# A change to a kernel

A Trainium2 kernel in raw Bass. Each change is traced through the code before it is run; then its result is given, and at the end why.

## The inputs

From the reference program:

~~~python
kernel_name = 'mk_flamingo_gated_d1_seqx_r8_a8e2fe'
~~~

The reference program's inputs, by name, type and shape:

~~~text
x: float32 [4, 256, 256]
ctx_2048: float32 [4, 256, 256]
g_xattn: float32 [1]
g_ffn: float32 [1]
L0_xattn_ln_w: float32 [256]
L0_xattn_ln_b: float32 [256]
L0_xattn_wq: float32 [2048, 256]
L0_xattn_wq_scale: float32 []
L0_xattn_q_in_scale: float32 [256]
L0_xattn_wqx: float32 [2048, 256]
L0_xattn_wqx_scale: float32 []
L0_xattn_qx_in_scale: float32 [256]
L0_xattn_wk: float32 [1024, 256]
L0_xattn_wk_scale: float32 []
L0_xattn_k_in_scale: float32 [256]
L0_xattn_wv: float32 [1024, 256]
L0_xattn_wv_scale: float32 []
L0_xattn_v_in_scale: float32 [256]
L0_xattn_w_kv_x: float32 [2048, 256]
L0_xattn_qln_w: float32 [128]
L0_xattn_qln_b: float32 [128]
L0_xattn_kln_w: float32 [128]
L0_xattn_kln_b: float32 [128]
L0_xattn_qxln_w: float32 [128]
L0_xattn_qxln_b: float32 [128]
L0_xattn_kxln_w: float32 [128]
L0_xattn_kxln_b: float32 [128]
L0_xattn_wproj: float32 [256, 4096]
L0_xattn_proj_w_scale: float32 []
L0_xattn_proj_in_scale: float32 []
L0_xattn_proj_smooth: float32 [4096]
L0_ffn_gate_w: float32 [64, 256]
L0_ffn_gate_up_proj: float32 [64, 256, 192]
L0_ffn_down_proj: float32 [64, 96, 256]
L0_ffn_shared_gate_w: float32 [192, 256]
L0_ffn_shared_up_w: float32 [192, 256]
L0_ffn_shared_down_w: float32 [256, 192]
~~~

## The kernel

This version passes the check below. Parts that the changes do not touch are left out, as marked.

~~~python
import concourse.bass as bass
from concourse import mybir
from contextlib import ExitStack
def flamingo_kernel(nc: bass.Bass, t: dict, out: bass.AP):
    F32 = mybir.dt.float32
    F32R = mybir.dt.float32r
    BF16 = mybir.dt.bfloat16
    U16 = mybir.dt.uint16
    ALU = mybir.AluOpType
    ACT = mybir.ActivationFunctionType
    AX = mybir.AxisListType
    P = 128
    NB, SEQ, H = t["x"].shape
    D = t["L0_xattn_qln_w"].shape[0]
    G = t["L0_xattn_wk"].shape[0] // D
    HPG = t["L0_xattn_wq"].shape[0] // D // G
    T = NB * SEQ
    NT = T // P
# ... lines 19 to 23 left out
    I = I2 // 2
# ... lines 25 to 29 left out
    VRING = 5
    XW = H + E + 2
    FP8_MAX = 448.0
    SM_SCALE = float(D) ** -0.5
    assert (NB, SEQ, H, D, G, HPG) == (4, 256, 256, 128, 8, 2)
    SCALARS = ["L0_xattn_wq_scale", "L0_xattn_wk_scale", "L0_xattn_wv_scale", "L0_xattn_wqx_scale",
               "L0_xattn_proj_in_scale", "L0_xattn_proj_w_scale", "g_xattn", "g_ffn"]
    ctx = ExitStack()
    attn_mem = ExitStack()
    with ctx:
        def sb(name, shape, dt=F32, of=attn_mem):
            return of.enter_context(nc.sbuf_tensor(name, shape, dt))
        def sem(name):
            return ctx.enter_context(nc.semaphore(name))
# ... lines 44 to 49 stand in the diff
        gate_raw = w_raw[0:E, 0, :]
        shared_raw = w_raw[0:SI // 2, 1:5, :]
        sdown_raw = w_raw[:, 5:7, 0:SI]
        w_up_a = sb("w_up_a", [P, 2, 2, HC, I2], of=ctx)
        w_down_a = sb("w_down_a", [I, 2, 2, H], of=ctx)
        wq0_raw = w_up_a[:, :, :, :, :].rearrange("p u e c j -> p (u e c j)")[:, 0:4 * H].rearrange(
            "p (r h) -> p r h", h=H)
# ... lines 57 to 63 stand in the diff
        rvec = sb("rvec", [P, 52])
        wscale = sb("wscale", [P, 4, HC])
        LNW, LNB, INS, QW, KW, SMO = 0, 2, 4, 12, 16, 20
        acc = sb("acc", [P, NT, H])
        yT = acc[:, :, :].rearrange("p (b c) h -> p b c h", b=NB)
        wkvT = sb("wkvT", [P, 2, HC, NTYPE, 4 * P], F32R)
        wqT = sb("wqT", [P, 2, 2, HC, 4 * P], F32R)
        wpT = sb("wpT", [P, 2, 2, NTYPE * HPG, H], F32R)
        ss = sb("ss", [P, 12])
        var8 = sb("var8", [P, 12])
        rstd = sb("rstd", [P, 12])
        q_tok = sb("q_tok", [P, TPB, 4 * D])
        k_tok = sb("k_tok", [P, TPB, 4 * D])
        qk_f = sb("qk_f", [P, 2, 512])
        qT = sb("qT", [P, 2, NTYPE, HPG, SEQ], F32R)
        kT = sb("kT", [P, 2, NTYPE, 2, SEQ], F32R)
        v_sb = sb("v_sb", [P, VRING, NTYPE, 2, D])
        negmax = sb("negmax", [P, 4, TPB])
        psum_row = sb("psum_row", [P, 4, TPB])
        rsum = psum_row
        p_sb = sb("p_sb", [P, 4, TPB, SEQ])
        pT_sb = sb("pT_sb", [P, NTYPE, HPG, TPB, SEQ])
        y2_bf = sb("y2_bf", [P, 2, NTYPE, HPG * SEQ], BF16)
        y_bf, yc_bf = y2_bf[:, 0, :, :], y2_bf[:, 1, :, :]
        mg_bf = sb("mg_bf", [P, NTYPE, HPG * SEQ], BF16)
        catq = sb("catq", [P, 2, NTYPE * HPG, SEQ], F32R)
        ctx_raw = p_sb[:, :, :, :].rearrange("p a b c -> p (a b) c")
        h_sb = pT_sb[:, :, :, :, :].rearrange("p a b c d -> p (a b c) d")
        stat = q_tok[:, 0, 0:6 * NT].rearrange("p (n k) -> p n k", k=6)
        mv = q_tok[:, 0, 6 * NT:8 * NT].rearrange("p (n k) -> p n k", k=2)
        rs8 = q_tok[:, 0, 8 * NT:9 * NT]
        q_y = [wp_raw[:, :, :, :].rearrange("p a b c -> p (a b c)").bitcast(BF16).rearrange("p (i k) -> p i k", k=SEQ),
               v_sb[:, 3:5, :, :, :].rearrange("p a b c d -> p (a b c d)").bitcast(BF16)
               .rearrange("p (i k) -> p i k", k=SEQ)]
        q_mg = [qk_f[:, :, :].rearrange("p a b -> p (a b)").bitcast(BF16).rearrange("p (i k) -> p i k", k=SEQ),
                y2_bf[:, :, :, :].rearrange("p i a b -> p (i a b)").rearrange("p (i k) -> p i k", k=SEQ)]
        proj_ps = attn_mem.enter_context(nc.psum_tensor("proj_ps", [P, 2, 512], F32))
        s_ps = attn_mem.enter_context(nc.psum_tensor("s_ps", [P, 2, TPB, SEQ], F32))
        pT_ps = attn_mem.enter_context(nc.psum_tensor("pT_ps", [P, 2, TPB, SEQ], F32))
        aux_ps = attn_mem.enter_context(nc.psum_tensor("aux_ps", [P, 2, 512], F32))
        attn_mem.close()
# ... lines 105 to 113 stand in the diff
        lrec = sm("lrec", [P, NT])
        hxT = sm("hxT", [P, HC, T])
        w_up_b = sm("w_up_b", [P, 2, 2, HC, I2])
        w_down_b = sm("w_down_b", [I, 2, 2, H])
        w_up = [w_up_a[:, 0], w_up_a[:, 1], w_up_b[:, 0], w_up_b[:, 1]]
        w_down = [w_down_a[:, 0], w_down_a[:, 1], w_down_b[:, 0], w_down_b[:, 1]]
        sguT = sm("sguT", [P, HC, 2 * SI])
        sdT = sm("sdT", [SI // 2, 2, H])
        sg_act = sm("sg_act", [P, 2, SI])
        s_up = sm("s_up", [P, 2, SI])
        s_act = sm("s_act", [P, 2, SI])
        s_actT = sm("s_actT", [SI // 2, 2, 2, P])
        lsh = sm("lsh", [P, NT, E])
        lexp = sm("lexp", [P, NT, E])
        top8 = sm("top8", [P, NT, 8])
        marked = sm("marked", [P, NT, E + 2])
        mask = sm("mask", [P, NT, E])
# ... lines 131 to 149 left out
        out_ps = ctx.enter_context(nc.psum_tensor("out_ps", [P, NT, H], F32))
        work_ps = ctx.enter_context(nc.psum_tensor("work_ps", [P, 4, 512], F32))
# ... lines 152 to 178 left out
        aux_filled = sem("aux_filled")
        aux_free = [sem("aux_free0"), sem("aux_free1")]
# ... lines 181 to 187 left out
        qk_normed = sem("qk_normed")
        qk_hi_ready = {x: sem(f"qk_hi_ready_{x}") for x in ("TQ", "TX", "TKs", "TKx")}
        qk_lo_ready = {x: sem(f"qk_lo_ready_{x}") for x in ("TQ", "TX", "TKs", "TKx")}
# ... lines 191 to 200 left out
        gate_ready = sem("gate_ready")
# ... lines 202 to 247 left out
        NSUB = G * NB
        NU = NSUB // 2
        MAXLAG = 2
        KV_ORDER = [(0, 0), (1, 0), (0, 1), (1, 1)]
        class Sub:
            def __init__(self, a):
                self.a, self.n, self.gi = a, a // 2, a % 2
                self.b, self.j = self.n % NB, self.n // NB
                self.g = 2 * self.j + self.gi
                self.m = 4 * a
        def sub(a):
            return Sub(a) if 0 <= a < NSUB else None
        def kv_at(i):
            n, t = (i + 1) // 2, 1 - i % 2
            return (n, t) if n < NU else None
        def kv_seq(n, t):
            return 0 if (n, t) == (0, 0) else 4 * n + 2 * t - 1
        def q_seq(a):
            return min(2 * a + 2, 2 * NSUB - 1)
        def weight_fills(i, slot):
            j, at = i // 8, i % 8
            nxt = j + 1 < G // 2
            if at == 6 and nxt:
# ... lines 271 to 278 stand in the diff
            for i in range(NSUB + MAXLAG):
                s0, s1, s2 = sub(i), sub(i - 1), sub(i - 2)
                names += [("TX", s1.a)] if s1 else []
                names += weight_fills(i, 1)
                names += [("Vx", s2.a)] if s2 else []
# ... lines 284 to 293 stand in the diff
            def __init__(self, *name):
                i = FILL_AT[name]
                self.bank, self.filled, self.free, self.drained = i % 2, i + 1, i // 2, i // 2 + 1
        def wait(eng, s, value):
            if not (isinstance(value, int) and value <= 0):
                eng.wait_ge(s, value)
        def pair_slots(it, kind):
            for u in range(RING + (kind == "last")):
                yield (it * RING + u, u % RING, not (kind == "first" and u == 0), u < RING,
                       not (kind == "last" and u >= RING - 1))
        NIT = NPAIR // RING
        F_BANK = [0, 1, 0, 0, 0]
        LN_STEPS = [(0, 0, 0), (0, 0, 1), (1, 0, 0), (0, 1, 0), (1, 0, 1), (0, 1, 1), (1, 1, 0), (0, 0, 2), (1, 1, 1),
                    (0, 0, 3), (1, 0, 2), (0, 1, 2), (1, 0, 3), (0, 1, 3), (1, 1, 2), (1, 1, 3)]
        LN_STATS = [(i, b) for scale, i, b in LN_STEPS if not scale]
        block = ctx.enter_context(nc.Block())
        def qk_parts(x):
            if x in ("TKs", "TKx"):
# ... lines 312 to 315 left out
        def _(sp):
# ... lines 317 to 330 left out
            def load_kv(j, x):
                a, b = ((("L0_xattn_wk", 0), ("L0_xattn_wv", 0)), (("L0_xattn_w_kv_x", 0), ("L0_xattn_w_kv_x", G * D)))[x]
# ... lines 333 to 337 left out
            def load_wp(g):
                for ty in range(NTYPE):
                    sp.dma_start(wp_raw[:, :, ty, :],
                                 t["L0_xattn_wproj"][:, bass.ds(g * (HPG * D) + ty * G * HPG * D, HPG * D)]
# ... lines 342 to 353 left out
            for i, name in enumerate(SCALARS):
                sp.dma_start(scal[:, i:i + 1], t[name].partition_broadcast(P)).then_inc(scal_loaded, 16)
            sp.wait_ge(aux_filled, Fill("KV", 1, 1, 0).filled)
            load_wq(1, w_raw[:, 4:8, :], w_loaded[1])
            load_kv(1, 0)
            sp.wait_ge(aux_filled, Fill("WQ", 1, 0).filled)
# ... lines 360 to 363 left out
            for j in range(G // 2):
                if j > 0:
                    sp.wait_ge(aux_filled, Fill("KV", 1, 0, j).filled)
                    load_wq(2 * j, w_raw[:, 0:4, :], w_loaded[0])
                    sp.wait_ge(aux_filled, Fill("KV", 1, 1, j).filled)
                    load_wq(2 * j + 1, w_raw[:, 4:8, :], w_loaded[1])
                    if j + 1 < G // 2:
                        sp.wait_ge(aux_filled, Fill("WQ", 1, 2 * j).filled)
                        load_kv(j + 1, 0)
                sp.wait_ge(aux_filled, Fill("WQ", 1, 2 * j + 1).filled)
                if j + 1 < G // 2:
# ... lines 375 to 382 left out
                sp.wait_ge(aux_filled, Fill("WP", 1, 2 * j).filled)
                load_wp(2 * j + 1)
                sp.wait_ge(aux_filled, Fill("WP", 1, 2 * j + 1).filled)
                if j + 1 < G // 2:
                    load_wp(2 * j + 2)
            sp.wait_ge(qk_normed, 2 * NSUB)
# ... lines 389 to 400 left out
            for n in range(0, NT, 2):
                sp.wait_ge(x2_ready, n + 2)
                sp.dma_start(out_v[:, n:n + 2, :], x_sb[:, n:n + 2, :]).then_inc(out_stored, 16)
            sp.wait_ge(out_stored, 16 * (NT // 2))
        @block.gpsimd
        def _(pool):
            nc.gpsimd.memset(vec_rows[:, :], 0.0).then_inc(rows_clear, 1)
            nc.gpsimd.memset(ident[:, :], 0.0).then_inc(memset_done, 1)
            nc.gpsimd.memset(center[:, :], -1.0 / D).then_inc(memset_done, 1)
            nc.gpsimd.memset(minus_half[:, :], -0.5).then_inc(memset_done, 1)
            pool.wait_ge(memset_done, 3)
            for m, fill in ((ident, 1.0), (center, 1.0 - 1.0 / D)):
# ... lines 413 to 428 left out
            def rstd_of(seq, last, w):
                at = slice(0, 4) if w == 4 else slice(4, 12)
                pool.wait_ge(ss_ready, seq + 1)
                pool.sem_inc(pool_turn, 1)
                nc.gpsimd.tensor_scalar(var8[:, at], ss[:, at], 1.0 / D, EPS, ALU.mult, ALU.add
                                        ).then_inc(pool_chain, 1)
                pool.wait_ge(pool_chain, seq + 1)
                wait(pool, qk_normed, last + 1)
                nc.gpsimd.tensor_tensor(rstd[:, at], var8[:, at], minus_half[:, 0:w], ALU.pow
# ... lines 438 to 442 left out
            def p_norm(s, r):
                pool.wait_ge(rsum_ready, s.m + (r + 1))
                pool.sem_inc(pool_turn, 1)
                for st in range(TPB):
                    ins = nc.gpsimd.tensor_scalar(p_sb[:, r, st, :], p_sb[:, r, st, :], rsum[:, r, st:st + 1], 1.0,
                                                  ALU.mult, ALU.mult)
                ins.then_inc(p_ready, 1)
            def round_cat(s, ty):
# ... lines 451 to 454 left out
                nc.gpsimd.tensor_tensor(catq[:, s.gi, ty * HPG:(ty + 1) * HPG, :].rearrange("p a b -> p (a b)"),
                                        yc_bf[:, ty, :], mg_bf[:, ty, :], ALU.subtract).then_inc(catq_ready, 1)
            def f_pow(b):
                pool.wait_ge(f_var_ready, b + 1)
                nt = slice(TPB * b, TPB * (b + 1))
                nc.gpsimd.tensor_tensor(f_rstd[:, nt], f_mv[:, nt, 1], minus_half[:, 0:TPB], ALU.pow
                                        ).then_inc(f_rstd_ready, 1)
            rstd_kv(0, 0)
            quant_sub(1)
            for i in range(NSUB + MAXLAG):
                s0, s1, s2, kv = sub(i), sub(i - 1), sub(i - 2), kv_at(i)
                if i == NSUB + 1:
                    f_pow(2)
                if s2:
                    round_cat(s2, 0)
                if kv:
                    rstd_kv(*kv)
                if i == 0:
                    quant_sub(2)
                if s1:
                    p_norm(s1, 0)
                    p_norm(s1, 1)
                if s2:
                    round_cat(s2, 1)
                if s0:
                    rstd_q(s0)
                if i == 0:
                    quant_sub(3)
# ... lines 483 to 491 stand in the diff
            nc.gpsimd.memset(zero_row[:, :], 0.0).then_inc(f_const_ready, 1)
            nc.gpsimd.iota(from_end[:, :], pattern=[[-1, T]], base=T, channel_multiplier=0,
                           allow_small_or_imprecise_dtypes=True).then_inc(f_const_ready, 1)
            nc.gpsimd.memset(pick[:, :, :], 0.0).then_inc(f_const_clear, 1)
            pool.wait_ge(f_const_clear, 1)
            nc.gpsimd.affine_select(out=pick[:, :, :], in_=pick[:, :, :], compare_op=ALU.not_equal, fill=1.0,
                                    base=0, pattern=[[-1, 2], [-2, NPAIR]], channel_multiplier=1
                                    ).then_inc(f_const_ready, 1)
            nc.gpsimd.iota(iota_t[:, :], pattern=[[1, T]], base=0, channel_multiplier=0,
                           allow_small_or_imprecise_dtypes=True).then_inc(f_const_ready, 1)
            def shared_mult(n):
                pool.wait_ge(shared_silu_ready, n + 1)
                wait(pool, shared_T_filled, n - 1)
                nc.gpsimd.tensor_tensor(s_act[:, n % 2, :], s_up[:, n % 2, :], sg_act[:, n % 2, :],
                                        ALU.mult).then_inc(shared_act_ready, 1)
            for n in range(NT):
# ... lines 508 to 531 left out
        def _(act):
# ... lines 533 to 552 left out
            def kv_hi(c, x, j):
                f = Fill("KV", c, x, j)
# ... lines 555 to 558 left out
                src = aux_ps[:, f.bank, :]
# ... lines 560 to 565 left out
            def wq_hi(c, g):
                f = Fill("WQ", c, g)
# ... lines 568 to 571 left out
                src = aux_ps[:, f.bank, :]
# ... lines 573 to 587 left out
            nc.scalar.activation(gate[:, 0:1], scal[:, 6:7], ACT.Tanh).then_inc(gate_ready, 1)
            nc.scalar.activation(gate[:, 2:3], scal[:, 7:8], ACT.Tanh).then_inc(gate_ready, 1)
            def wp_hi(ty, g):
                f = Fill("WP", ty, g)
                act.wait_ge(aux_filled, f.filled)
                nc.scalar.activation(wpT[:, g % 2, 0, 2 * ty:2 * ty + 2, :].rearrange("p a b -> p (a b)"),
                                     aux_ps[:, f.bank, :], ACT.Copy).then_inc(wphi_ready, 1)
            def weights_hi(i, slot):
                for kind, a, *at in weight_fills(i, slot):
                    {"KV": kv_hi, "WQ": wq_hi, "WP": wp_hi}[kind](a, *at)
# ... lines 598 to 609 left out
            def evac_v(n, t):
                at = 2 * n + t
                if at == 3:
                    act.wait_ge(xq_ready, NB)
                if at >= VRING:
                    act.wait_ge(aux_filled, Fill("Vx", 2 * ((at - VRING) // 2) + 1).filled)
                nc.scalar.activation(v_sb[:, at % VRING, :, :, :].rearrange("p y g d -> p y (g d)"),
                                     proj_ps[:, :, 2 * D:4 * D], ACT.Copy).then_inc(v_ready, 1)
            def evac_Tq(s, ty):
                f = Fill("TX" if ty else "TQ", s.a)
# ... lines 620 to 624 left out
                nc.scalar.activation(qk_f[:, 0, :], aux_ps[:, f.bank, :],
                                     ACT.Identity, scale=vec[:, w:w + 1], bias=vec[:, w + 1:w + 2]
                                     ).then_inc(aux_free[f.bank], 1)
            def evac_Tk(n, ty):
                f = Fill("TKx" if ty else "TKs", n)
# ... lines 630 to 632 left out
                wait(act, qk_lo_ready["TKx" if ty == 0 else "TKs"], n + ty)
                w = KW + 2 * ty
                nc.scalar.activation(qk_f[:, 1, :], aux_ps[:, f.bank, :],
                                     ACT.Identity, scale=vec[:, w:w + 1], bias=vec[:, w + 1:w + 2]
                                     ).then_inc(aux_free[f.bank], 1)
            def q_hi(s, ty):
                x = "TX" if ty else "TQ"
                f = Fill(x, s.a)
                act.wait_ge(aux_free[f.bank], f.drained)
# ... lines 642 to 644 left out
            def k_hi(n, ty):
                x = "TKx" if ty else "TKs"
                f = Fill(x, n)
                act.wait_ge(aux_free[f.bank], f.drained)
# ... lines 649 to 659 left out
            def y_of(s, ty):
                f = Fill("Vx" if ty else "Vs", s.a)
# ... lines 662 to 665 left out
                for h in range(HPG):
                    at = SMO + (ty * G + s.g) * HPG + h
                    ins = nc.scalar.activation(y_bf[:, ty, h * SEQ:(h + 1) * SEQ],
                                               aux_ps[:, f.bank, h * SEQ:(h + 1) * SEQ], ACT.Copy,
                                               scale=rvec[:, at:at + 1])
                ins.then_inc(aux_free[f.bank], 1)
# ... lines 672 to 691 left out
            for i in range(NSUB + MAXLAG):
                s0, s1, s2, kv = sub(i), sub(i - 1), sub(i - 2), kv_at(i)
                if s1 and s1.gi == 0:
# ... lines 695 to 709 left out
                if s2:
                    y_of(s2, 1)
                weights_hi(i, 2)
                if s0:
                    squares_q(s0)
                weights_hi(i, 3)
                if s0 and s0.gi == 0:
                    evac_Tk(s0.n, 0)
                    k_hi(s0.n, 0)
                if s1:
                    exps(s1, 2)
                    exps(s1, 3)
                    y_of(s1, 0)
                if s0:
                    evac_Tq(s0, 0)
# ... lines 725 to 731 stand in the diff
            act.wait_ge(x1_ready, NT)
            for i, (dst, src) in enumerate((
                    (sguT[:, 0, :], work_ps[:, 1, 0:2 * SI]), (sguT[:, 1, :], work_ps[:, 2, 0:2 * SI]),
                    (sdT[:, :, :].rearrange("p a h -> p (a h)"), work_ps[0:SI // 2, 3, :]))):
                act.wait_ge(prep_filled, i + 1)
                nc.scalar.activation(dst, src, ACT.Copy).then_inc(prep_ready, 1)
                if i == 1:
                    act.wait_ge(lsh_ready, 1)
                    nc.scalar.activation(lexp[:, 0:NT - TPB, :], lsh[:, 0:NT - TPB, :], ACT.Exp).then_inc(lexp_ready, 1)
            evac_fT(4)
            act.wait_ge(lsh_ready, 2)
            nc.scalar.activation(lexp[:, NT - TPB:, :], lsh[:, NT - TPB:, :], ACT.Exp).then_inc(lexp_ready, 1)
            for n in range(NT):
# ... lines 745 to 751 left out
            shared_T(NT - 1)
# ... lines 753 to 779 left out
        def _(dve):
            chain = [0]
            def link(ins):
                chain[0] += 1
                ins.then_inc(dve_chain, 1)
                dve.wait_ge(dve_chain, chain[0])
            def ln_step(scale, i, b):
                src = (x_sb, h_sb)[i]
                tiles = range(TPB * b, TPB * (b + 1))
                if scale:
                    dve.wait_ge(rstd8_ready, LN_STATS.index((i, b)) + 1)
                    for n in tiles:
                        ins = nc.vector.tensor_scalar(h_sb[:, n, :], src[:, n, :], mv[:, n, 0:1], rs8[:, n:n + 1],
                                                      ALU.subtract, ALU.mult)
                    ins.then_inc(h_ready, 1)
                else:
# ... lines 796 to 801 left out
                    link(ins)
                    for n in tiles:
                        ins = nc.vector.bn_aggr(mv[:, n, :], stat[:, n, :])
                    link(ins)
                    nt = slice(TPB * b, TPB * (b + 1))
                    nc.vector.tensor_scalar_add(mv[:, nt, 1], mv[:, nt, 1], EPS).then_inc(var8_ready, 1)
            def vectors():
                dve.wait_ge(vec_filled, 1)
                link(nc.vector.tensor_copy(vec[:, :], proj_ps[:, 0, 0:52]))
                link(nc.vector.tensor_scalar(vec[:, QW:QW + 4], vec[:, QW:QW + 4], SM_SCALE, None, ALU.mult))
                nc.vector.reciprocal(rvec[:, INS:INS + 8], vec[:, INS:INS + 8])
                nc.vector.reciprocal(rvec[:, SMO:SMO + 32], vec[:, SMO:SMO + 32]).then_inc(vec_ready, 1)
            def weight_scales():
                dve.wait_ge(scal_loaded, 16 * len(SCALARS))
                for i in range(4):
                    ins = nc.vector.tensor_scalar(wscale[:, i, :], vec[:, INS + 2 * i:INS + 2 * i + 2],
                                                  scal[:, i:i + 1], None, ALU.mult)
                ins.then_inc(wscale_ready, 1)
            def quant(b):
# ... lines 821 to 823 left out
                link(nc.vector.tensor_scalar(y, y, FP8_MAX, -FP8_MAX, ALU.min, ALU.max))
                link(nc.vector.tensor_scalar(mg.bitcast(U16), y.bitcast(U16), 0x7F80, None, ALU.bitwise_and))
                link(nc.vector.tensor_scalar(mg, mg, 2.0 ** -6, 24.0, ALU.max, ALU.mult))
# ... lines 827 to 832 left out
            W_COUNT = {name: i + 1 for i, name in enumerate(n for n in all_fills() if n[0] in ("KV", "WQ"))}
            WP_COUNT = {name: i + 1 for i, name in enumerate(n for n in all_fills() if n[0] == "WP")}
            def kv_lo(c, x, j):
                f = Fill("KV", c, x, j)
                hi = wkvT[:, 0, c, x, :].bitcast(F32)
                lo = wkvT[:, 1, c, x, :]
                src = aux_ps[:, f.bank, :]
                dve.wait_ge(whi_ready, W_COUNT["KV", c, x, j])
                if x == 0:
                    for a, ty in ((0, 1), (256, 2)):
                        ins = nc.vector.scalar_tensor_tensor(lo[:, a:a + 256], src[:, a:a + 256], wscale[:, ty, c:c + 1],
                                                             hi[:, a:a + 256], ALU.mult, ALU.subtract)
                else:
                    ins = nc.vector.tensor_tensor(lo, src, hi, ALU.subtract)
                ins.then_inc(aux_free[f.bank], 1)
            def wq_lo(c, g):
                f = Fill("WQ", c, g)
                hi = wqT[:, g % 2, 0, c, :].bitcast(F32)
                lo = wqT[:, g % 2, 1, c, :]
                src = aux_ps[:, f.bank, :]
                dve.wait_ge(whi_ready, W_COUNT["WQ", c, g])
                for a, ty in ((0, 0), (256, 3)):
                    ins = nc.vector.scalar_tensor_tensor(lo[:, a:a + 256], src[:, a:a + 256], wscale[:, ty, c:c + 1],
                                                         hi[:, a:a + 256], ALU.mult, ALU.subtract)
                ins.then_inc(aux_free[f.bank], 1)
# ... lines 858 to 873 left out
            def wp_lo(ty, g):
                f = Fill("WP", ty, g)
                dve.wait_ge(wphi_ready, WP_COUNT["WP", ty, g])
                blk = slice(2 * ty, 2 * ty + 2)
                nc.vector.tensor_tensor(wpT[:, g % 2, 1, blk, :].rearrange("p a b -> p (a b)"),
                                        aux_ps[:, f.bank, :],
                                        wpT[:, g % 2, 0, blk, :].rearrange("p a b -> p (a b)").bitcast(F32),
                                        ALU.subtract).then_inc(aux_free[f.bank], 1)
            def weights_lo(i, slot):
                for kind, a, *at in weight_fills(i, slot):
                    {"KV": kv_lo, "WQ": wq_lo, "WP": wp_lo}[kind](a, *at)
# ... lines 885 to 888 left out
            def scaled_kv(n, t):
                dve.wait_ge(rstd_ready, kv_seq(n, t) + 1)
                dve.wait_ge(v_ready, 2 * n + t + 1)
                if n > 0:
                    dve.wait_ge(aux_filled, Fill("TKx", n - 1).filled)
                nc.vector.tensor_tensor(
# ... lines 895 to 897 left out
                    ALU.mult).then_inc(qk_normed, 1)
            def scaled_q(s):
                dve.wait_ge(rstd_ready, q_seq(s.a) + 1)
                if s.a > 0:
                    dve.wait_ge(aux_filled, Fill("TX", s.a - 1).filled)
                nc.vector.tensor_tensor(
# ... lines 904 to 906 left out
                    ALU.mult).then_inc(qk_normed, 1)
            def qk_lo(n, x):
                dve.wait_ge(qk_hi_ready[x], n + 1)
                full, (hi, lo) = qk_parts(x)
                nc.vector.tensor_tensor(lo, full, hi.bitcast(F32), ALU.subtract).then_inc(qk_lo_ready[x], 1)
# ... lines 912 to 918 left out
            def evac_pT(s, r):
                dve.wait_ge(pT_filled, s.m + (r + 1))
                if s.a > 0:
                    dve.wait_ge(aux_filled, Fill("Vs" if r < 2 else "Vx", s.a - 1).filled)
                nc.vector.tensor_copy(pT_sb[:, r // 2, r % 2, :, :], pT_ps[:, r % 2, :, :]).then_inc(pT_ready, 1)
            def magic(s, ty):
                f = Fill("Vx" if ty else "Vs", s.a)
                dve.wait_ge(aux_free[f.bank], f.drained)
# ... lines 927 to 933 left out
                nc.vector.tensor_scalar(mg_bf[:, ty, :], mg_bf[:, ty, :], 2.0 ** -6, 24.0, ALU.max, ALU.mult
                                        ).then_inc(magic_ready, 1)
            def add_acc(s):
                f = Fill("O", s.a)
                dve.wait_ge(aux_filled, f.filled)
                dst = acc[:, TPB * s.b:TPB * (s.b + 1), :].rearrange("p a b -> p (a b)")
                if s.g == 0:
                    ins = nc.vector.tensor_copy(dst, aux_ps[:, f.bank, :])
                else:
                    ins = nc.vector.tensor_tensor(dst, aux_ps[:, f.bank, :], dst, ALU.add)
                ins.then_inc(aux_free[f.bank], 1)
            def wait_sum(b):
                f = Fill("O", NSUB - 2 * NB + 2 * b + 1)
                dve.wait_ge(aux_free[f.bank], f.drained)
            def x1_stats(b):
                tiles = range(TPB * b, TPB * (b + 1))
                for n in tiles:
                    nc.vector.scalar_tensor_tensor(x_sb[:, n, :], acc[:, n, :], gate[:, 1:2], x_sb[:, n, :],
                                                   ALU.mult, ALU.add).then_inc(x1_ready, 1)
                dve.wait_ge(x1_ready, TPB * (b + 1))
                for n in tiles:
                    ins = nc.vector.bn_stats(f_stat[:, n, :], x_sb[:, n, :])
                link(ins)
                for n in tiles:
                    ins = nc.vector.bn_aggr(f_mv[:, n, :], f_stat[:, n, :])
                link(ins)
                nt = slice(TPB * b, TPB * (b + 1))
                nc.vector.tensor_scalar_add(f_mv[:, nt, 1], f_mv[:, nt, 1], EPS).then_inc(f_var_ready, 1)
            def x1_norm(b):
                dve.wait_ge(f_rstd_ready, b + 1)
                for n in range(TPB * b, TPB * (b + 1)):
                    ins = nc.vector.tensor_scalar(xs[:, n, 0:H], x_sb[:, n, :], f_mv[:, n, 0:1], f_rstd[:, n:n + 1],
                                                  ALU.subtract, ALU.mult)
                ins.then_inc(hx_ready, 1)
            sums(0, 4)
            quant(1)
            scaled_kv(0, 0)
            wq_lo(0, 0)
            wq_lo(1, 0)
# ... lines 973 to 985 stand in the diff
                    quant(2)
                if s1:
                    maxes(s1, 0)
                weights_lo(i, 1)
                if s1:
                    maxes(s1, 1)
                    qk_lo(s1.a, "TX")
                    recip(s1, 0)
                if kv:
                    scaled_kv(*kv)
                if s1:
                    recip(s1, 1)
# ... lines 998 to 1007 stand in the diff
                    evac_pT(s1, 0)
                if s0:
                    sums(q_seq(s0.a), 8)
                if i == 0:
                    quant(3)
# ... lines 1013 to 1030 stand in the diff
                    qk_lo(s0.a, "TQ")
                if s0 and s0.gi == 0:
# ... lines 1033 to 1042 stand in the diff
            def logits_less_max(i, lo, hi):
                dve.wait_ge(logits_done, NB - 1 + i)
                link(nc.vector.tensor_reduce(nlmax[:, lo:hi], logits[:, lo:hi, :], AX.X, ALU.max, negate=True))
                nc.vector.tensor_tensor(lsh[:, lo:hi, :], logits[:, lo:hi, :],
                                        nlmax[:, lo:hi].unsqueeze(2).to_broadcast([P, hi - lo, E]), ALU.add
                                        ).then_inc(lsh_ready, 1)
            def choose(i, lo, hi):
                dve.wait_ge(lexp_ready, i + 1)
                link(nc.vector.tensor_reduce(lsum[:, lo:hi], lexp[:, lo:hi, :], AX.X, ALU.add))
                link(nc.vector.reciprocal(lrec[:, lo:hi], lsum[:, lo:hi]))
                nc.vector.tensor_tensor(scores_v[:, lo:hi, :], lexp[:, lo:hi, :],
                                        lrec[:, lo:hi].unsqueeze(2).to_broadcast([P, hi - lo, E]), ALU.mult
                                        ).then_inc(scores_ready, 1)
                dve.wait_ge(scores_ready, i + 1)
                for n in range(lo, hi):
                    ins = nc.vector.max(top8[:, n, :], scores_v[:, n, :])
                link(ins)
                link(nc.vector.memset(top8[:, lo:hi, K:8], -1.0))
# ... lines 1061 to 1063 left out
                link(ins)
# ... lines 1065 to 1067 left out
            x1_stats(NB - 1)
            logits_less_max(0, *early)
            x1_norm(NB - 1)
# ... lines 1071 to 1074 left out
            for i in range(2):
                dve.wait_ge(maskT_filled, i + 1)
                part = slice(i * 512, (i + 1) * 512)
                nc.vector.tensor_tensor(rank[:, part], work_ps[0:E, 0, :], from_end[:, part], ALU.mult
                                        ).then_inc(rank_ready, 1)
            dve.wait_ge(rank_ready, 2)
            for r in range(CAP // 8):
                link(nc.vector.max(firsts[:, 8 * r:8 * r + 8], rank[:, :]))
                if r < CAP // 8 - 1:
                    link(nc.vector.match_replace(rank[:, :], firsts[:, 8 * r:8 * r + 8], rank[:, :], 0.0))
            nc.vector.tensor_scalar(tok[:, :], firsts[:, :], -1.0, float(T), ALU.mult, ALU.add).then_inc(tok_ready, 1)
# ... lines 1086 to 1090 left out
            def take_scores(it, i, u):
                dve.wait_ge(gx_loaded[u], it * 16 + 16)
                for e in range(2):
                    half = slice(e * CAP, (e + 1) * CAP)
                    ins = nc.vector.tensor_scalar(w_slot[half, u % 2:u % 2 + 1],
                                                  gx[half, u, :][:, bass.ds(i * 2 + (H + e), 1)],
                                                  1.0, None, ALU.mult)
                ins.then_inc(w_slot_ready, 1)
            def eo_lo(i, u):
                dve.wait_ge(eo_hi_ready, i + 1)
                nc.vector.scalar_tensor_tensor(eo[:, 1, :], work_ps[:, 3, 0:H], w_slot[:, u % 2:u % 2 + 1],
                                               eo[:, 0, :].bitcast(F32), ALU.mult, ALU.subtract).then_inc(eo_ready, 1)
# ... lines 1103 to 1106 left out
            def gated(i):
                dve.wait_ge(silu_ready, i + 1)
                wait(dve, hidT_filled, i)
                nc.vector.tensor_tensor(hid[:, :], work_ps[:, 1, I:2 * I], silu_g[:, :], ALU.mult
# ... lines 1111 to 1128 left out
            dve.wait_ge(gate_ready, 2)
            dve.wait_ge(combined, NPAIR)
            for n in range(NT):
                nc.vector.scalar_tensor_tensor(x_sb[:, n, :], out_ps[:, n, :], gate[:, 2:3], x_sb[:, n, :],
                                               ALU.mult, ALU.add).then_inc(x2_ready, 1)
        @block.tensor
        def _(pe):
# ... lines 1136 to 1151 left out
            def center_or_turn(dst, blocks, c, centered):
                for j in range(4):
                    blk = blocks[:, j, c * P:(c + 1) * P]
                    if j < centered:
                        ins = nc.tensor.matmul(dst[:, j * P:(j + 1) * P], blk, center[:, :], start=True, stop=True)
# ... lines 1157 to 1159 left out
            def fill_kv(c, x, j):
                f = Fill("KV", c, x, j)
                pe.wait_ge(w_loaded[x], 64 * j + 32 if x == 1 or j == 0 else 64 * j)
                wait(pe, aux_free[f.bank], f.free)
                center_or_turn(aux_ps[:, f.bank, :], w_raw[:, 4 * x:4 * x + 4, :], c, 2)
            def fill_wq(c, g):
                f = Fill("WQ", c, g)
# ... lines 1167 to 1170 left out
                wait(pe, aux_free[f.bank], f.free)
                center_or_turn(aux_ps[:, f.bank, :], wq0_raw if g == 0 else w_raw[:, 4 * (g % 2):4 * (g % 2) + 4, :],
# ... lines 1173 to 1183 left out
            def wait_drained(*names):
                for bank in range(2):
                    last = max((Fill(*n).drained for n in names if Fill(*n).bank == bank), default=0)
                    wait(pe, aux_free[bank], last)
            def project_kv(n, t):
# ... lines 1189 to 1194 left out
                wait(pe, qk_normed, seq)
# ... lines 1196 to 1211 left out
            def project_q(s):
                seq = q_seq(s.a)
                if s.b == 0:
                    wait_drained(("WQ", 0, s.g), ("WQ", 1, s.g))
                wait(pe, qk_normed, seq)
                wait(pe, v_ready, min(s.a + 2, 2 * NU))
                for t in range(TPB):
                    for x in range(2):
                        for c in range(HC):
                            for part in range(2):
                                ins = nc.tensor.matmul(proj_ps[:, t, x * 256:(x + 1) * 256],
                                                       xq[:, s.b, 3 * x, c, t * P:(t + 1) * P],
                                                       wqT[:, s.gi, part, c, x * 256:(x + 1) * 256],
                                                       start=(c == 0 and part == 0), stop=(c == HC - 1 and part == 1))
                ins.then_inc(proj_done, 1)
            def fill_Tq(s, ty):
                f = Fill("TX" if ty else "TQ", s.a)
                pe.wait_ge(qk_normed, q_seq(s.a) + 1)
                pe_free(f)
                for h in range(HPG):
                    for t in range(TPB):
                        at = (2 * ty + h) * D
                        ins = nc.tensor.transpose(aux_ps[:, f.bank, h * SEQ + t * P:h * SEQ + (t + 1) * P],
                                                  q_tok[:, t, at:at + D], ident[:, :])
                ins.then_inc(aux_filled, 1)
            def fill_Tk(n, ty):
                f = Fill("TKx" if ty else "TKs", n)
                pe.wait_ge(qk_normed, kv_seq(n, 1) + 1)
                pe_free(f)
                for gi in range(2):
                    for t in range(TPB):
                        at = (2 * ty + gi) * D
                        ins = nc.tensor.transpose(aux_ps[:, f.bank, gi * SEQ + t * P:gi * SEQ + (t + 1) * P],
                                                  k_tok[:, t, at:at + D], ident[:, :])
                ins.then_inc(aux_filled, 1)
            def pe_free(f):
                wait(pe, aux_free[f.bank], f.free)
            def scores(s, k):
                ty, h = k // 2, k % 2
                pe.wait_ge(qk_lo_ready["TKx" if ty else "TKs"], s.n + 1)
# ... lines 1252 to 1255 left out
                for st in range(TPB):
                    for i, (a, b) in enumerate(((0, 0), (0, 1), (1, 0))):
                        ins = nc.tensor.matmul(s_ps[:, k % 2, st, :], qT[:, a, ty, h, st * P:(st + 1) * P],
                                               kT[:, b, ty, s.gi, :], start=(i == 0), stop=(i == 2))
# ... lines 1260 to 1268 left out
            def fill_pv(s, ty):
                f = Fill("Vx" if ty else "Vs", s.a)
                pe_free(f)
                pe.wait_ge(pT_ready, s.m + 2 * (ty + 1))
                for tt in range(TPB):
                    ins = nc.tensor.matmul(aux_ps[:, f.bank, :], v_sb[:, (2 * s.n + tt) % VRING, ty, s.gi, :],
                                           pT_sb[:, ty, :, tt, :], start=(tt == 0), stop=(tt == TPB - 1))
                ins.then_inc(aux_filled, 1)
            def fill_op(s):
                f = Fill("O", s.a)
                if s.b == 0:
                    wait_drained(("WP", 0, s.g), ("WP", 1, s.g))
                pe_free(f)
                pe.wait_ge(catq_ready, s.a * 4 + 4)
                for tt in range(TPB):
                    for blk in range(NTYPE * HPG):
                        for part in range(2):
                            ins = nc.tensor.matmul(aux_ps[:, f.bank, tt * H:(tt + 1) * H],
                                                   catq[:, s.gi, blk, tt * P:(tt + 1) * P],
                                                   wpT[:, s.gi, part, blk, :],
                                                   start=(blk == 0 and part == 0),
                                                   stop=(blk == NTYPE * HPG - 1 and part == 1))
                ins.then_inc(aux_filled, 1)
            def fill_wp(ty, g):
                f = Fill("WP", ty, g)
                pe.wait_ge(wp_loaded, g * 32 + 32)
                pe_free(f)
                for h in range(HPG):
                    for o in range(2):
                        ins = nc.tensor.transpose(aux_ps[:, f.bank, h * H + o * P:h * H + (o + 1) * P],
                                                  wp_raw[:, o, ty, h * D:(h + 1) * D], ident[:, :])
                ins.then_inc(aux_filled, 1)
            def fill_weights(i, slot):
                for kind, a, *at in weight_fills(i, slot):
                    {"KV": fill_kv, "WQ": fill_wq, "WP": fill_wp}[kind](a, *at)
            def fill_fT(i):
                if i == 0:
                    pe.wait_ge(raw_loaded, 16 * 4)
                    pe.wait_ge(qk_normed, 2 * NSUB)
                    pe.wait_ge(v_ready, 2 * NU)
                    for c in range(HC):
                        ins = nc.tensor.transpose(proj_ps[:, 0, c * E:(c + 1) * E], gate_raw[:, c * P:(c + 1) * P],
                                                  ident[0:E, 0:E])
                else:
                    pe.wait_ge(hx_ready, i)
                    if i >= 2:
                        pe.wait_ge(fT_ready, {2: 1, 3: 3, 4: 4}[i])
                    for c in range(HC):
                        for tt in range(TPB):
                            ins = nc.tensor.transpose(proj_ps[:, F_BANK[i], c * SEQ + tt * P:c * SEQ + (tt + 1) * P],
                                                      xs[:, TPB * (i - 1) + tt, c * P:(c + 1) * P], ident[:, :])
                ins.then_inc(fT_filled, 1)
            def router_logits(b):
                pe.wait_ge(fT_ready, b + 2)
                for n in range(TPB * b, TPB * (b + 1)):
                    for c in range(HC):
                        ins = nc.tensor.matmul(proj_ps[:, 1, n * E:(n + 1) * E], hxT[:, c, n * P:(n + 1) * P],
                                               gateT[:, c, :], start=(c == 0), stop=(c == HC - 1))
                ins.then_inc(logits_done, 1)
# ... lines 1328 to 1332 left out
            for i in range(NSUB + MAXLAG):
                s0, s1, s2, kv = sub(i), sub(i - 1), sub(i - 2), kv_at(i)
                if kv:
                    project_kv(*kv)
                if s2:
                    fill_pT(s2, 3)
                if s1:
                    fill_Tq(s1, 1)
                fill_weights(i, 1)
                if s1:
                    scores(s1, 0)
                    scores(s1, 1)
                if s2:
                    fill_pv(s2, 1)
                fill_weights(i, 2)
                if s1:
                    scores(s1, 2)
                if s0:
                    project_q(s0)
                if s1:
                    fill_pT(s1, 0)
                    fill_pT(s1, 1)
# ... lines 1355 to 1368 stand in the diff
                    fill_Tq(s0, 0)
                if s1:
                    fill_pT(s1, 2)
                if s0 and s0.gi == 0:
# ... lines 1373 to 1382 stand in the diff
                    ins = nc.tensor.transpose(work_ps[:, 1 + c, a * (SI // 2):(a + 1) * (SI // 2)],
                                              shared_raw[:, a, c * P:(c + 1) * P], ident[0:SI // 2, 0:SI // 2])
                ins.then_inc(prep_filled, 1)
            for a in range(2):
                for o in range(HC):
                    ins = nc.tensor.transpose(work_ps[0:SI // 2, 3, a * H + o * P:a * H + (o + 1) * P],
                                              sdown_raw[:, o, a * (SI // 2):(a + 1) * (SI // 2)], ident[:, :])
            ins.then_inc(prep_filled, 1)
            fill_fT(4)
            router_logits(NB - 1)
            def shared_up(n):
                pe.wait_ge(prep_ready, 2 + n % 2)
                wait(pe, shared_silu_ready, n - 1)
# ... lines 1396 to 1419 left out
            for n in range(NT):
                shared_transpose(n)
                if n + 2 < NT:
# ... lines 1423 to 1447 left out
            def combine(u, part):
                for n in range(NT):
# ... lines 1450 to 1505 left out
~~~

## The check

Each version is built for the chip and then run in the instruction-level simulator with its race detector on. The run must end, and the outputs must be finite and agree with the reference within bounds. A version can fail by a data race, a semaphore race, a deadlock, NaN or inf, wrong values, a read of memory that it has not written, or a refusal by the build. The simulator fills memory that was never written with NaN and refuses most reads of bytes that still belong to an earlier tile.

## Change 1, to the kernel above

~~~diff
--- before.py
+++ after.py
@@ -44,6 +44,10 @@
         ident = sb("ident", [P, P], of=ctx)
         minus_half = sb("minus_half", [P, 16], of=ctx)
         scal = sb("scal", [P, 8], of=ctx)
+        center = sb("center", [P, P], of=ctx)
+        f_stat = center[:, 0:6 * NT].rearrange("p (n k) -> p n k", k=6)
+        f_mv = center[:, 6 * NT:8 * NT].rearrange("p (n k) -> p n k", k=2)
+        f_rstd = center[:, 8 * NT:9 * NT]
         gate = sb("gate", [P, 4], of=ctx)
         x_sb = sb("x_sb", [P, NT, H], of=ctx)
         w_raw = sb("w_raw", [P, 8, H], of=ctx)
@@ -57,7 +61,6 @@
         wp_raw = sb("wp_raw", [P, 2, NTYPE, HPG * D])
         xq = sb("xq", [P, NB, 4, HC, SEQ], F32R)
         ctxT = sb("ctxT", [P, 2, HC, T], F32R)
-        center = sb("center", [P, P])
         sq = sb("sq", [P, 8 * D])
         vec_rows = sq[:, 0:P]
         vec = sb("vec", [P, 52])
@@ -105,9 +108,6 @@
         def sm(name, shape, dt=F32):
             return sb(name, shape, dt, of=ctx)
         xs = sm("xs", [P, NT, XW])
-        f_stat = sm("f_stat", [P, NT, 6])
-        f_mv = sm("f_mv", [P, NT, 2])
-        f_rstd = sm("f_rstd", [P, NT])
         gateT = sm("gateT", [P, HC, E])
         nlmax = sm("nlmax", [P, NT])
         lsum = sm("lsum", [P, NT])
@@ -271,8 +271,8 @@
                 return [("KV", c, x, j + 1) for c, x in {1: KV_ORDER[0:1], 2: KV_ORDER[1:3], 3: KV_ORDER[3:4]}[slot]]
             if at == 7 and nxt:
                 return {2: [("WQ", 0, 2 * j + 2)], 3: [("WQ", 1, 2 * j + 2)]}.get(slot, [])
-            if j < G // 2 and at in (0, 1, 3) and slot < 3:
-                return [{0: ("WQ", slot - 1, 2 * j + 1), 1: ("WP", slot - 1, 2 * j), 3: ("WP", slot - 1, 2 * j + 1)}[at]]
+            if j < G // 2 and at in (0, 2, 3) and slot < 3:
+                return [{0: ("WQ", slot - 1, 2 * j + 1), 2: ("WP", slot - 1, 2 * j), 3: ("WP", slot - 1, 2 * j + 1)}[at]]
             return []
         def all_fills():
             names = [("KV", c, x, 0) for c, x in KV_ORDER] + [("WQ", 0, 0), ("WQ", 1, 0)]
@@ -284,10 +284,11 @@
                 names += weight_fills(i, 2)
                 names += weight_fills(i, 3)
                 names += [("TKs", s0.n)] if s0 and s0.gi == 0 else []
-                names += [("O", s2.a)] if s2 else []
+                names += [("O", i - 3)] if i >= 3 else []
                 names += [("Vs", s1.a)] if s1 else []
                 names += [("TQ", s0.a)] if s0 else []
                 names += [("TKx", s0.n)] if s0 and s0.gi == 0 else []
+            names += [("O", NSUB - 1)]
             return names
         FILL_AT = {name: i for i, name in enumerate(all_fills())}
         class Fill:
@@ -483,9 +484,12 @@
                 if s1:
                     p_norm(s1, 2)
                     p_norm(s1, 3)
+                if i == NSUB - 3:
+                    f_pow(0)
+                if i == NSUB - 1:
+                    f_pow(1)
                 if i == NSUB:
-                    f_pow(0)
-                    f_pow(1)
+                    pool.wait_ge(qk_normed, 2 * NSUB)
                     nc.gpsimd.memset(xs[:, :, H + E:], -1.0).then_inc(fillers_ready, 1)
             f_pow(NB - 1)
             pool.wait_ge(x1_ready, NT)
@@ -725,7 +729,6 @@
                     q_hi(s0, 0)
                 if i == NSUB:
                     evac_fT(0)
-                if i == NSUB + 1:
                     evac_fT(1)
                     evac_fT(2)
             evac_fT(3)
@@ -973,13 +976,7 @@
             for i in range(NSUB + MAXLAG):
                 s0, s1, s2, kv = sub(i), sub(i - 1), sub(i - 2), kv_at(i)
                 if i == NSUB + 1:
-                    x1_norm(1)
-                if i == NSUB:
-                    dve.wait_ge(gate_ready, 1)
-                    link(nc.vector.tensor_scalar(gate[:, 1:2], gate[:, 0:1], scal[:, 4:5], scal[:, 5:6],
-                                                 ALU.mult, ALU.mult))
-                    wait_sum(0)
-                    x1_stats(0)
+                    x1_norm(2)
                 if kv:
                     sums(kv_seq(*kv), 4)
                 if i == 0:
@@ -998,10 +995,8 @@
                 if s2:
                     magic(s2, 1)
                 if i == NSUB:
-                    wait_sum(1)
-                    x1_stats(1)
-                if i == NSUB + 1:
-                    x1_norm(2)
+                    x1_norm(0)
+                    x1_norm(1)
                 weights_lo(i, 2)
                 if s1:
                     maxes(s1, 2)
@@ -1013,18 +1008,18 @@
                 if s1:
                     evac_pT(s1, 1)
                 weights_lo(i, 3)
+                if i >= 3:
+                    add_acc(sub(i - 3))
                 if s1:
                     maxes(s1, 3)
-                if s0 and s0.gi == 0:
-                    qk_lo(s0.n, "TKs")
-                if s2:
-                    add_acc(s2)
-                if s1:
                     recip(s1, 2)
                 if s0:
                     scaled_q(s0)
                 if s1:
                     recip(s1, 3)
+                if s0 and s0.gi == 0:
+                    qk_lo(s0.n, "TKs")
+                if s1:
                     evac_pT(s1, 2)
                     magic(s1, 0)
                 if s0:
@@ -1033,10 +1028,14 @@
                     qk_lo(s0.n, "TKx")
                 if s1:
                     evac_pT(s1, 3)
-                if i == NSUB:
-                    wait_sum(2)
-                    x1_stats(2)
-                    x1_norm(0)
+                if i == NSUB - 4:
+                    dve.wait_ge(gate_ready, 1)
+                    link(nc.vector.tensor_scalar(gate[:, 1:2], gate[:, 0:1], scal[:, 4:5], scal[:, 5:6],
+                                                 ALU.mult, ALU.mult))
+                if i in (NSUB - 4, NSUB - 2, NSUB):
+                    wait_sum((i - NSUB + 4) // 2)
+                    x1_stats((i - NSUB + 4) // 2)
+            add_acc(sub(NSUB - 1))
             logits = proj_ps[:, 1, :].rearrange("p (n e) -> p n e", e=E)
             scores_v = xs[:, :, H:H + E]
             early, late = (0, NT - TPB), (NT - TPB, NT)
@@ -1355,14 +1354,10 @@
                 fill_weights(i, 3)
                 if s0 and s0.gi == 0:
                     fill_Tk(s0.n, 0)
+                if i >= 3:
+                    fill_op(sub(i - 3))
                 if s1:
                     scores(s1, 3)
-                if i == NSUB + 1:
-                    fill_fT(1)
-                    fill_fT(2)
-                    router_logits(0)
-                if s2:
-                    fill_op(s2)
                 if s1:
                     fill_pv(s1, 0)
                 if s0:
@@ -1373,10 +1368,14 @@
                     fill_Tk(s0.n, 1)
                 if i == NSUB:
                     fill_fT(0)
+                    fill_fT(1)
+                    fill_fT(2)
+                    router_logits(0)
+                    router_logits(1)
                 if i == NSUB + 1:
-                    router_logits(1)
                     fill_fT(3)
-                    router_logits(2)
+            fill_op(sub(NSUB - 1))
+            router_logits(2)
             pe.wait_ge(x1_ready, NT)
             for c in range(HC):
                 for a in range(4):
~~~

### Trace

1. Hunks in order.
 - `center` [P,128] moves from `attn_mem` to `ctx`; `f_stat`, `f_mv`, `f_rstd` become its columns 0:48, 48:64, 64:72.
 - The old `center` and the three `sm` tensors go.
 - `weight_fills`: WP of group 2j moves from at=1 to at=2.
 - `all_fills`: O is listed at lag 3 before `Vs`, with O(31) last.
 - Pool: `f_pow(0)` at i=29, `f_pow(1)` at i=31, a `qk_normed` wait before the `xs` memset.
 - ACT: `evac_fT(1)`, `evac_fT(2)` go to i=32.
 - DVE: `x1_norm`, `x1_stats`, `add_acc` and `qk_lo(...,"TKs")` move; `add_acc(sub(NSUB - 1))` follows the loop.
 - PE: `fill_op` at lag 3 before `scores(s1, 3)`; `fill_fT(1)`, `fill_fT(2)`, `router_logits(0)`, `router_logits(1)` at i=32; O(31) and logits 2 after the loop.

2. Constants: G=8, NB=4, so NSUB=32, NU=16, NT=8, and the loops run i=0..33. `f_*` needs 48+16+8=72 columns, within 128.

3. Is `center` still read when `x1_stats(0)` overwrites it? Readers are `center_or_turn` under KV and WQ fills. The last are WQ(·,6) at i=23 and WQ(·,7) at i=24 (j=3, at=0). KV at at=6 stops at i=22, since `nxt` is false for j=3. `x1_stats(0)` runs at i=28 on DVE, and `wq_lo` at i=24 waited on `whi_ready`, behind ACT's work on the filled bank. The reads are ordered before the write, and no printed later line reads `center` as a matrix.

4. Does the fill list match PE's order? The list per trip is TX(s1), slot 1, Vx(s2), slot 2, slot 3, TKs, O(i-3), Vs(s1), TQ, TKx. PE issues `fill_Tq(s1, 1)`, weights 1, `fill_pv(s2, 1)`, weights 2, weights 3, `fill_Tk(…, 0)`, `fill_op(sub(i - 3))`, `fill_pv(s1, 0)`, `fill_Tq(s0, 0)`, `fill_Tk(…, 1)`. i=3 gives O(0), i=33 gives O(30), then O(31). Identical, so bank, filled and free values match. `aux_free` increments from ACT and DVE on one bank remain ordered by the bank's next fill, which waits for `f.free`.

5. Can the earlier O stall the ring? Odd middle trip: TX, Vx, O, Vs, TQ. O needs TX drained (ACT), Vs needs Vx drained, TQ needs O drained. DVE drains O in `add_acc` before `maxes(s1, 3)`, and PE fills O before `scores(s1, 3)`; the orders agree. O(i-3) needs `catq_ready` 4(i-3)+4, from `round_cat` in Pool trip i-1 after DVE's `magic` of trip i-1. At i=8j+2 the list is TX, WP0, Vx, WP1, TKs, O; O needs WP1 drained by `weights_lo(i, 2)`, earlier on DVE. No cycle.

6. Does lag 3 let `catq` be overwritten? Slot is `s.gi`, so sub s+2 reuses it at trip s+4. Its wait lines are left out. The printed order is enough for ty 0: `round_cat(s+2, 0)` needs `magic(s+2, 0)`, run by DVE at trip s+3 after that trip's `add_acc(sub(s))`, which waited for O(s). The need follows from the data: `mg_bf` is the operand that `magic_ready` announces. ty 1 comes later still.

7. `wpT` slot g%2. Even slot: the last reader of group 2j-2 is sub 8j-2, now at trip 8j+1; WP(·,2j) now fills at 8j+2. At the old position it would have met that reader in the same trip, so this shift is what the lag needs. Odd slot: last reader 8j-1 at trip 8j+2, WP(·,2j+1) at 8j+3. ACT writes only after `aux_filled` reaches WP's count, later on PE, and matmuls complete in program order according to the Trainium skill's TensorE page. First users: sub 8j at 8j+3, sub 8j+1 at 8j+4, both after their fills and behind `wait_drained`.

8. SP loads: WQ(1,2j+1) at 8j, WP(1,2j) at 8j+2, WP(1,2j+1) at 8j+3, next KV at 8j+6. SP's waits keep that order, and `load_wp(2j+1)` is triggered before it is needed. Lines 375-382 are left out.

9. Are the sums complete at `x1_stats`? `wait_sum(0)` names O(25); i=28 does `add_acc(sub(25))` first. i=30: O(27), and i=32: O(29). Block 3 needs O(31), which `add_acc(sub(NSUB - 1))` gives before `x1_stats(NB - 1)`; the lines between are partly left out. The gate product is linked at i=28 after `gate_ready` 1, before its first use.

10. Pool and DVE: `f_pow(0)` at i=29 needs `x1_stats(0)` at the end of DVE's 28; `f_pow(1)` at 31 needs DVE's 30; `f_pow(2)` at 33 needs DVE's 32. `x1_norm(0)` and `x1_norm(1)` at i=32 are satisfied by earlier Pool trips. `x1_norm(2)` at 33 needs Pool to finish trip 32, whose inputs come from DVE's trip 32. No circle.

11. Does `xs` overwrite live attention data now that `x1_norm(0)` is earlier? `xs` takes the start of the freed area, over `wp_raw` and the front of `xq`. The last `wp_raw` read is WP(·,7) at i=27, passed by `wp_lo`. All `xq` reads end with `project_q` of sub 31 at i=31, whose result DVE consumed for `scaled_q`. Pool's memset no longer has that implied by `f_pow`, but `pool.wait_ge(qk_normed, 2 * NSUB)` restores it: 64 normalisations come after every projection.

12. The other tail tensors: `gateT` and `hxT` follow `xs` inside `xq` territory, written by ACT only after PE's `fill_fT(0)` waited for `qk_normed` 64. Tensors further on shift 512-288=224 bytes relative to late attention buffers. Printed ACT and Pool writers of those wait for `x1_ready` NT, after O(31) is added. Lines 389-400 of SP are left out. The attention-phase total is unchanged; the tail grows by 224 bytes, small.

13. Could i=32 deadlock? DVE's `evac_pT(s1, 3)` for sub 31 waits for PE's `fill_pT(s2, 3)` at i=33, so PE must finish trip 32 first. There `fill_fT(1)` and `fill_fT(2)` need `hx_ready` 1 and 2, issued by DVE after `magic(s2, 1)`, before that `evac_pT`. `fill_fT(2)` also needs `fT_ready` 1, and the logits need 2 and 3, from ACT's `evac_fT` 0, 1, 2 at the end of its own trip 32; ACT's earlier work (exps, `y_of(31, 0)`) needs only earlier DVE work. PE proceeds. Keeping `x1_stats(2)` after `evac_pT` harms nothing: `fill_fT(3)` is at PE's 33.

14. PSUM banks of `proj_ps`: fT 1 uses bank 1 after `qk_normed` 64 and `v_ready` 32; logits 0 enters bank 1 after `fT_ready` 2, when ACT has read it. fT 2, 3, 4 use bank 0 with waits 1, 3, 4. Logits 1 and 2 write bank 1 while ACT reads bank 0 only. DVE reads logits at `logits_done` 3, and logits 3 needs the later `x1_norm(NB - 1)`. No collision.

15. Moved `qk_lo(…,"TKs")`: `recip(s1, 2)` and `recip(s1, 3)` now come before it and need exps, which ACT issues after `k_hi(s0.n, 0)`, free of the low part. `evac_Tk(n, 1)` waits for TKs low, still before DVE's TKx step. `scores` of this n start next trip. Closes.

16. No fault appears. The riskiest new access is DVE's `bn_stats` into `center` at i=28, closed by `dve.wait_ge(whi_ready, W_COUNT["WQ", c, g])` at i=24. Remaining doubt lies in left-out waits. The forecast is a pass.

Verdict before the run: it passes the check (chance of passing: 87 in 100).

### Result

The version failed with a data race.

~~~text
RaceCondition: Single-core race (core 0)
READ(acc) without proper synchronization with prior op WRITE(acc) which is DVE instruction #1015, but this READ is only synchronized with DVE instructions through #1014.
Prior Instruction I-5787 : DVE TensorTensor wait:S[aux_filled]>=239 out=[dt.float32@acc_set+1536:[[2048, 128], [1, 512]]] in=[dt.float32@aux_ps_set:[[1024, 128], [1, 512]], dt.float32@acc_set+1536:[[2048, 128], [1, 512]]] op=AluOpType.add  update:S[aux_free0]++1
Current Instruction I-5789 : DVE TensorTensor wait:S[aux_filled]>=240 out=[dt.float32@acc_set+1536:[[2048, 128], [1, 512]]] in=[dt.float32@aux_ps_set+512:[[1024, 128], [1, 512]], dt.float32@acc_set+1536:[[2048, 128], [1, 512]]] op=AluOpType.add  update:S[aux_free1]++1
~~~

## Trying a fix

DVE instruction #1015 (I-5787, `aux_filled` 239, incrementing `aux_free0`) adds O(30) into `acc_set+1536`. I-5789 (`aux_filled` 240, `aux_free1`) adds O(31) and reads the same `acc`, synchronised only through #1014. Subs 30 and 31 both have b=3. At i=33 `add_acc(sub(i - 3))` takes sub 30, `s0` and `s1` are empty, and the new `add_acc(sub(NSUB - 1))` follows directly. Its wait counts a fill that depends on the other bank, not on O(30)'s addition. Elsewhere the two additions of a block fall in different trips, where later fills need the earlier drain. A repair must make DVE wait for O(30)'s completion. O(30)'s own `aux_free` count supplies it; only this last call needs it.

~~~diff
--- before.py
+++ after.py
@@ -1036,4 +1036,6 @@
                     wait_sum((i - NSUB + 4) // 2)
                     x1_stats((i - NSUB + 4) // 2)
+            f = Fill("O", NSUB - 2)
+            dve.wait_ge(aux_free[f.bank], f.drained)
             add_acc(sub(NSUB - 1))
             logits = proj_ps[:, 1, :].rearrange("p (n e) -> p n e", e=E)
~~~

O(30) is the last fill of bank 0, so its drained count is reached only when its addition has completed, and no later increment on that semaphore can race with the wait. The increment is already issued ahead on DVE, so no deadlock follows. The remaining risk is the tail that the race hid: the order before `x1_stats(NB - 1)` likely rests on a left-out `wait_sum`, and shifted tail tensors may meet live data. Chance of passing: 85 in 100.

The patched version passed the check.

The run confirms that waiting for O(30)'s drain removes the race, and that no second fault hid behind it in the check; the patched version was not run on a chip. It cures the fault and keeps the whole change. It gives up only that O(31)'s addition may issue while O(30)'s is finishing. The order before `x1_stats(NB - 1)` was a guess at left-out lines; the printed lines show no other place to mend.

## Why change 1 failed

The rule is that queue order does not make a same-engine read-after-write safe, from the Trainium skill's VectorE page. In the passing kernel `magic(s2, 1)` of the next trip stood between the adds; its wait for Vx(31)'s drain, 120 in bank 0, went beyond O(30)'s 119. Chip harm is unclear: the page measured stale tails and scalars, while here each column is read again a 512-column stream later.

The trace in hindsight. Step 9 is where it went wrong. It asked whether the sums are complete and closed block 3 with "O(31), which `add_acc(sub(NSUB - 1))` gives before `x1_stats(NB - 1)`". It did not ask whether two successive DVE adds into one block need a wait between them.

Step 4 had checked the fill list and "then O(31)", but only for its match with PE's order and for bank reuse. The alternating banks found there could have shown that O(31)'s fill count implies nothing about O(30)'s drain.

Step 16's "No fault appears" and its placing of the remaining doubt in left-out waits fall with this. The 224-byte sum in step 12 and the bank order in step 14 recount correctly.

To carry over. When an accumulating read-modify-write is moved out of a pipelined loop, check what completion wait separates it from the previous one on the same engine and bytes in the drained last trips. The count of a fill in the other PSUM bank supplies that wait where the fill, or one before it in PE's order, waited for the earlier addition's drain.
